# Attention schedule rebuilt: paired generators replaced by a step-indexed software pipeline with split-out Q preparation and a deferred PV epilogue

A Trainium2 kernel in raw Bass, reviewed for correctness before it was run.

## The reference

~~~python
import numpy as np
import jax
import jax.numpy as jnp
def _softmax(x, axis=-1):
    return jax.nn.softmax(x, axis=axis)
def _gelu(x):
    return jax.nn.gelu(x, approximate=True)
def _silu(x):
    return jax.nn.silu(x)
def _sigmoid(x):
    return jax.nn.sigmoid(x)
def _layernorm(x, axis=-1, eps=1e-05):
    m = jnp.mean(x, axis=axis, keepdims=True)
    v = jnp.var(x, axis=axis, keepdims=True)
    return (x - m) / jnp.sqrt(v + eps)
def _scatter_add(tgt, idx, src, axis=0):
    return tgt.at[idx].add(src)
def _segment_sum(src, seg, n):
    return jax.ops.segment_sum(src, seg, n)
kernel_name = 'mk_adaln_d2_jaxref_r8_0a9a56'
def setup_inputs(seed: int=0):
    np.random.seed(seed)
    _w = jnp.asarray
    def _L0_attn_setup():
        import jax, jax.numpy as jnp
        import numpy as np
        B, T, D, H = (2, 256, 128, 16)
        key = jax.random.key(seed)
        k0, k1, k2, k3 = jax.random.split(key, 4)
        s = 0.02
        return {'x': jax.random.normal(k0, (B, T, D), dtype=jnp.float32), 'Wqkv': jax.random.normal(k1, (3 * D, D), dtype=jnp.float32) * s, 'Wout': jax.random.normal(k2, (D, D), dtype=jnp.float32) * s, 'bout': jax.random.normal(k3, (D,), dtype=jnp.float32) * s}
    _L0_attn_in = _L0_attn_setup()
    def _L0_ffn_setup():
        import jax, jax.numpy as jnp
        import numpy as np
        B, T, D, F, E = (2, 128, 128, 512, 8)
        EPS = 1e-06
        key = jax.random.key(seed)
        k = jax.random.split(key, 5)
        scale = 0.02
        return {'x': jax.random.normal(k[0], (B, T, D), dtype=jnp.float32), 'rms_w': jnp.ones((D,), dtype=jnp.float32), 'gate_w': jax.random.normal(k[1], (E, D), dtype=jnp.float32) * scale, 'W1': jax.random.normal(k[2], (E, D, F), dtype=jnp.float32) * scale, 'b1': jnp.zeros((E, F), dtype=jnp.float32), 'W2': jax.random.normal(k[3], (E, F, D), dtype=jnp.float32) * scale, 'b2': jnp.zeros((E, D), dtype=jnp.float32)}
    _L0_ffn_in = _L0_ffn_setup()
    _L0_c = _w((lambda *s: np.random.randn(*s).astype(np.float32) * 0.05)(4, 128))
    _L0_wmod = _w((lambda *s: np.random.randn(*s).astype(np.float32) * 0.05)(128, 6 * 128) * 128 ** (-0.5))
    def _L1_attn_setup():
        import jax, jax.numpy as jnp
        import numpy as np
        B, S, H, NH, P = (1, 256, 128, 16, 2)
        D = H // NH
        SCALE = 1.0 / np.sqrt(D).astype(np.float32)
        def _lin(x, W, b):
            return x @ W + b
        def _split_heads(x):
            return x.reshape(*x.shape[:-2], x.shape[-2], NH, D).swapaxes(-3, -2)
        def _merge_heads(x):
            return x.swapaxes(-3, -2).reshape(*x.shape[:-3], x.shape[-2], H)
        key = jax.random.key(seed)
        ks = jax.random.split(key, 20)
        w = lambda k, i, o: jax.random.normal(k, (i, o), jnp.float32) * 0.02
        inp = {'hidden_states': jax.random.normal(ks[0], (B, S, H), jnp.float32), 'past_states': jax.random.normal(ks[1], (P, B, S, H), jnp.float32), 'Wq': w(ks[2], H, H), 'bq': jnp.zeros((H,), jnp.float32), 'Wk': w(ks[3], H, H), 'bk': jnp.zeros((H,), jnp.float32), 'Wv': w(ks[4], H, H), 'bv': jnp.zeros((H,), jnp.float32), 'Wo': w(ks[5], H, H), 'bo': jnp.zeros((H,), jnp.float32), 'Wrq': w(ks[6], H, H), 'brq': jnp.zeros((H,), jnp.float32), 'Wrk': w(ks[7], H, H), 'brk': jnp.zeros((H,), jnp.float32), 'Wrv': w(ks[8], H, H), 'brv': jnp.zeros((H,), jnp.float32), 'Wg': w(ks[9], 2 * H, H), 'bg': jnp.zeros((H,), jnp.float32)}
        return inp
    _L1_attn_in = _L1_attn_setup()
    def _L1_ffn_setup():
        import jax, jax.numpy as jnp
        import numpy as np
        B, T, D, F, E, TOP_K = (2, 256, 128, 512, 8, 2)
        INIT = 0.02
        key = jax.random.key(seed)
        k0, k1, k2, k3, k4 = jax.random.split(key, 5)
        x = jax.random.normal(k0, (B, T, D), dtype=jnp.float32)
        Wg = jax.random.normal(k1, (D, E), dtype=jnp.float32) * INIT
        W1 = jax.random.normal(k2, (E, D, F), dtype=jnp.float32) * INIT
        W3 = jax.random.normal(k3, (E, D, F), dtype=jnp.float32) * INIT
        W2 = jax.random.normal(k4, (E, F, D), dtype=jnp.float32) * INIT
        return {'x': x, 'Wg': Wg, 'W1': W1, 'W3': W3, 'W2': W2}
    _L1_ffn_in = _L1_ffn_setup()
    _L1_c = _w((lambda *s: np.random.randn(*s).astype(np.float32) * 0.05)(4, 128))
    _L1_wmod = _w((lambda *s: np.random.randn(*s).astype(np.float32) * 0.05)(128, 6 * 128) * 128 ** (-0.5))
    _d = {'L0_attn_x': _L0_attn_in['x'], 'L0_attn_Wqkv': _L0_attn_in['Wqkv'], 'L0_attn_Wout': _L0_attn_in['Wout'], 'L0_attn_bout': _L0_attn_in['bout'], 'L0_ffn_rms_w': _L0_ffn_in['rms_w'], 'L0_ffn_gate_w': _L0_ffn_in['gate_w'], 'L0_ffn_W1': _L0_ffn_in['W1'], 'L0_ffn_b1': _L0_ffn_in['b1'], 'L0_ffn_W2': _L0_ffn_in['W2'], 'L0_ffn_b2': _L0_ffn_in['b2'], 'L0_c': _L0_c, 'L0_wmod': _L0_wmod, 'L1_attn_past_states': _L1_attn_in['past_states'], 'L1_attn_Wq': _L1_attn_in['Wq'], 'L1_attn_bq': _L1_attn_in['bq'], 'L1_attn_Wk': _L1_attn_in['Wk'], 'L1_attn_bk': _L1_attn_in['bk'], 'L1_attn_Wv': _L1_attn_in['Wv'], 'L1_attn_bv': _L1_attn_in['bv'], 'L1_attn_Wo': _L1_attn_in['Wo'], 'L1_attn_bo': _L1_attn_in['bo'], 'L1_attn_Wrq': _L1_attn_in['Wrq'], 'L1_attn_brq': _L1_attn_in['brq'], 'L1_attn_Wrk': _L1_attn_in['Wrk'], 'L1_attn_brk': _L1_attn_in['brk'], 'L1_attn_Wrv': _L1_attn_in['Wrv'], 'L1_attn_brv': _L1_attn_in['brv'], 'L1_attn_Wg': _L1_attn_in['Wg'], 'L1_attn_bg': _L1_attn_in['bg'], 'L1_ffn_Wg': _L1_ffn_in['Wg'], 'L1_ffn_W1': _L1_ffn_in['W1'], 'L1_ffn_W3': _L1_ffn_in['W3'], 'L1_ffn_W2': _L1_ffn_in['W2'], 'L1_c': _L1_c, 'L1_wmod': _L1_wmod}
    _x0 = _d['L0_attn_x']
    _d['L0_attn_x'] = jax.random.normal(jax.random.fold_in(jax.random.key(seed), 1), (4, 512, 128), dtype=_x0.dtype)
    del _x0
    return _d
def reference(L0_attn_x, L0_attn_Wqkv, L0_attn_Wout, L0_attn_bout, L0_ffn_rms_w, L0_ffn_gate_w, L0_ffn_W1, L0_ffn_b1, L0_ffn_W2, L0_ffn_b2, L0_c, L0_wmod, L1_attn_past_states, L1_attn_Wq, L1_attn_bq, L1_attn_Wk, L1_attn_bk, L1_attn_Wv, L1_attn_bv, L1_attn_Wo, L1_attn_bo, L1_attn_Wrq, L1_attn_brq, L1_attn_Wrk, L1_attn_brk, L1_attn_Wrv, L1_attn_brv, L1_attn_Wg, L1_attn_bg, L1_ffn_Wg, L1_ffn_W1, L1_ffn_W3, L1_ffn_W2, L1_c, L1_wmod):
    def _L0_attn_ref(x, Wqkv, Wout, bout):
        import jax, jax.numpy as jnp
        import numpy as np
        B, T, D, H = (2, 256, 128, 16)
        b, t, d = x.shape
        h = H
        dh = d // h
        qkv = x @ Wqkv.T
        q, k, v = jnp.split(qkv, 3, axis=-1)
        def merge_heads(z):
            return z.reshape(b, t, h, dh).transpose(0, 2, 1, 3)
        q, k, v = map(merge_heads, (q, k, v))
        scale = dh ** (-0.5)
        dots = jnp.einsum('bhid,bhjd->bhij', q, k) * scale
        causal_mask = jnp.triu(jnp.ones((t, t), dtype=bool), 1)
        dots = jnp.where(causal_mask, -jnp.inf, dots)
        attn = jax.nn.softmax(dots, axis=-1)
        out = jnp.einsum('bhij,bhjd->bhid', attn, v)
        out = out.transpose(0, 2, 1, 3).reshape(b, t, d)
        return out @ Wout.T + bout
    def _L0_ffn_ref(x, rms_w, gate_w, W1, b1, W2, b2):
        import jax, jax.numpy as jnp
        import numpy as np
        B, T, D, F, E = (2, 128, 128, 512, 8)
        EPS = 1e-06
        ms = jnp.mean(x * x, axis=-1, keepdims=True)
        xn = x * jax.lax.rsqrt(ms + EPS) * rms_w
        logits = jnp.einsum('btd,ed->bte', xn, gate_w)
        scores = jax.nn.softmax(logits, axis=-1)
        top1_idx = jnp.argmax(scores, axis=-1)
        top1_score = jnp.max(scores, axis=-1)
        out = jnp.zeros_like(xn)
        for e in range(E):
            h = jax.nn.silu(jnp.einsum('btd,df->btf', xn, W1[e]) + b1[e])
            ye = jnp.einsum('btf,fd->btd', h, W2[e]) + b2[e]
            out = jnp.where((top1_idx == e)[..., None], ye, out)
        return out * top1_score[..., None]
    def _L1_attn_ref(hidden_states, past_states, Wq, bq, Wk, bk, Wv, bv, Wo, bo, Wrq, brq, Wrk, brk, Wrv, brv, Wg, bg):
        import jax, jax.numpy as jnp
        import numpy as np
        B, S, H, NH, P = (1, 256, 128, 16, 2)
        D = H // NH
        SCALE = 1.0 / np.sqrt(D).astype(np.float32)
        def _lin(x, W, b):
            return x @ W + b
        def _split_heads(x):
            return x.reshape(*x.shape[:-2], x.shape[-2], NH, D).swapaxes(-3, -2)
        def _merge_heads(x):
            return x.swapaxes(-3, -2).reshape(*x.shape[:-3], x.shape[-2], H)
        q = _split_heads(_lin(hidden_states, Wq, bq))
        k = _split_heads(_lin(hidden_states, Wk, bk))
        v = _split_heads(_lin(hidden_states, Wv, bv))
        scores = jnp.einsum('bhsd,bhtd->bhst', q, k) * SCALE
        attn = jax.nn.softmax(scores, axis=-1)
        ctx = jnp.einsum('bhst,bhtd->bhsd', attn, v)
        output = _lin(_merge_heads(ctx), Wo, bo)
        rq = _split_heads(_lin(output, Wrq, brq))
        rk = _split_heads(_lin(past_states, Wrk, brk))
        rv = _split_heads(_lin(past_states, Wrv, brv))
        rscores = jnp.einsum('bhsd,pbhtd->pbhst', rq, rk) * SCALE
        rattn = jax.nn.softmax(rscores, axis=-1)
        rctx = jnp.einsum('pbhst,pbhtd->pbhsd', rattn, rv)
        recursive_output = _merge_heads(rctx).mean(axis=0)
        gate = jax.nn.sigmoid(_lin(jnp.concatenate([output, recursive_output], axis=-1), Wg, bg))
        output = output * (1.0 - gate) + recursive_output * gate
        return output
    def _L1_ffn_ref(x, Wg, W1, W3, W2):
        import jax, jax.numpy as jnp
        import numpy as np
        B, T, D, F, E, TOP_K = (2, 256, 128, 512, 8, 2)
        INIT = 0.02
        Bb, Tt, Dd = x.shape
        xf = x.reshape(-1, Dd)
        logits = xf @ Wg
        top_v, top_i = jax.lax.top_k(logits, TOP_K)
        top_w = jax.nn.softmax(top_v, axis=-1)
        h1 = jnp.einsum('nd,edf->enf', xf, W1)
        h3 = jnp.einsum('nd,edf->enf', xf, W3)
        y = jnp.einsum('enf,efd->end', jax.nn.silu(h1) * h3, W2)
        y = jnp.transpose(y, (1, 0, 2))
        sel = jnp.take_along_axis(y, top_i[:, :, None], axis=1)
        out = jnp.sum(sel * top_w[:, :, None], axis=1)
        return out.reshape(Bb, Tt, Dd)
    x = L0_attn_x
    mod = (_silu(L0_c) @ L0_wmod).reshape(L0_c.shape[0], 6, 1, -1)
    sa, ca, ga, sb, cb, gb = (mod[:, 0], mod[:, 1], mod[:, 2], mod[:, 3], mod[:, 4], mod[:, 5])
    ga = (2 * (ga >= 0) - 1) * jnp.maximum(jnp.abs(ga), 0.25)
    gb = (2 * (gb >= 0) - 1) * jnp.maximum(jnp.abs(gb), 0.25)
    h = _layernorm(x, axis=-1) * (1 + ca) + sa
    x = x + ga * _L0_attn_ref(h, L0_attn_Wqkv, L0_attn_Wout, L0_attn_bout)
    h = _layernorm(x, axis=-1) * (1 + cb) + sb
    x = x + gb * _L0_ffn_ref(h, L0_ffn_rms_w, L0_ffn_gate_w, L0_ffn_W1, L0_ffn_b1, L0_ffn_W2, L0_ffn_b2)
    mod = (_silu(L1_c) @ L1_wmod).reshape(L1_c.shape[0], 6, 1, -1)
    sa, ca, ga, sb, cb, gb = (mod[:, 0], mod[:, 1], mod[:, 2], mod[:, 3], mod[:, 4], mod[:, 5])
    ga = (2 * (ga >= 0) - 1) * jnp.maximum(jnp.abs(ga), 0.25)
    gb = (2 * (gb >= 0) - 1) * jnp.maximum(jnp.abs(gb), 0.25)
    h = _layernorm(x, axis=-1) * (1 + ca) + sa
    x = x + ga * _L1_attn_ref(h, L1_attn_past_states, L1_attn_Wq, L1_attn_bq, L1_attn_Wk, L1_attn_bk, L1_attn_Wv, L1_attn_bv, L1_attn_Wo, L1_attn_bo, L1_attn_Wrq, L1_attn_brq, L1_attn_Wrk, L1_attn_brk, L1_attn_Wrv, L1_attn_brv, L1_attn_Wg, L1_attn_bg)
    h = _layernorm(x, axis=-1) * (1 + cb) + sb
    x = x + gb * _L1_ffn_ref(h, L1_ffn_Wg, L1_ffn_W1, L1_ffn_W3, L1_ffn_W2)
    return x
_drawn_inputs = setup_inputs
def setup_inputs(seed=0):
    import zlib
    import numpy as np
    out = dict(_drawn_inputs(seed))
    spreads = {'L0_ffn_rms_w': (1.0, 0.6),
     'L0_ffn_b1': (0.0, 0.8),
     'L0_ffn_b2': (0.0, 0.8),
     'L1_attn_bq': (0.0, 0.8),
     'L1_attn_bk': (0.0, 0.8),
     'L1_attn_bv': (0.0, 0.8),
     'L1_attn_bo': (0.0, 0.678),
     'L1_attn_brq': (0.0, 0.8),
     'L1_attn_brk': (0.0, 0.8),
     'L1_attn_brv': (0.0, 0.616),
     'L1_attn_bg': (0.0, 0.8)}
    factors = {'L0_attn_Wqkv': 8.0,
     'L0_attn_Wout': 8.0,
     'L0_attn_bout': 8.0,
     'L0_ffn_gate_w': 8.0,
     'L0_ffn_W1': 8.0,
     'L0_ffn_W2': 8.0,
     'L0_c': 7.614,
     'L0_wmod': 8.0,
     'L1_attn_past_states': 8.0,
     'L1_attn_Wq': 8.0,
     'L1_attn_Wk': 8.0,
     'L1_attn_Wv': 8.0,
     'L1_attn_Wo': 8.0,
     'L1_attn_Wrq': 8.0,
     'L1_attn_Wrk': 8.0,
     'L1_attn_Wrv': 8.0,
     'L1_attn_Wg': 8.0,
     'L1_ffn_Wg': 8.0,
     'L1_ffn_W1': 8.0,
     'L1_ffn_W3': 8.0,
     'L1_ffn_W2': 8.0,
     'L1_c': 2.999,
     'L1_wmod': 3.061}
    for name, (base, spread) in spreads.items():
        noise = np.random.default_rng([zlib.crc32(name.encode()), seed]).standard_normal(out[name].shape)
        drawn = base * np.exp(spread * noise) if base else spread * noise
        out[name] = jnp.asarray(drawn.astype(out[name].dtype))
    for name, factor in factors.items():
        out[name] = (out[name] * factor).astype(out[name].dtype)
    return out
~~~

## The kernel before

This version passed the check below.

Parts that the change does not touch are left out, as marked.

~~~python
from contextlib import ExitStack
import concourse.bass as bass
from concourse import mybir
F32 = mybir.dt.float32
F32R = mybir.dt.float32r
BF16 = mybir.dt.bfloat16
I32 = mybir.dt.int32
U32 = mybir.dt.uint32
ALU = mybir.AluOpType
ACT = mybir.ActivationFunctionType
AX = mybir.AxisListType
NB, NT, D, H, DH = 4, 16, 128, 16, 8
F, E = 512, 8
SCALE = DH ** -0.5
HI = -4096
QKW = 1040
def call(method, *args, **kw):
    return method, args, kw
class Queues:
    ENGINES = ("pe", "dve", "act", "pool", "sp")
    def __init__(self, nc, ctx):
        self.nc, self.ctx = nc, ctx
        self.items = {e: [] for e in self.ENGINES}
        self.sems = {e: ctx.enter_context(nc.semaphore("s_" + e)) for e in self.ENGINES}
        self.count = {}
    def put(self, eng, fn, *waits, sig=True):
        if sig:
            self.count[eng] = self.count.get(eng, 0) + 1
        self.items[eng].append((flat(waits), fn, eng if sig else None, 1))
        return (eng, self.count.get(eng, 0))
    def dma(self, eng, sem, fn, *waits):
        if sem not in self.sems:
            self.sems[sem] = self.ctx.enter_context(self.nc.semaphore("d_" + sem))
        self.count[sem] = self.count.get(sem, 0) + 16
        self.items[eng].append((flat(waits), fn, sem, 16))
        return (sem, self.count[sem])
    def now(self, *engs):
        return [(e, self.count[e]) for e in engs if self.count.get(e)]
    def emit(self, name, eng):
        seen = {}
        for waits, fn, sem, k in self.items[name]:
            need = {}
            for s, v in waits:
                need[s] = max(need.get(s, 0), v)
            for s, v in need.items():
                if seen.get(s, 0) < v:
                    eng.wait_ge(self.sems[s], v)
                    seen[s] = v
            if fn is None:
                continue
            method, args, kw = fn
            ins = method(*args, **kw)
            if sem is not None:
                ins.then_inc(self.sems[sem], k)
def flat(waits):
    out = []
    for w in waits:
        if isinstance(w, list):
            out += flat(w)
        elif w is not None:
            out.append(w)
    return out
def drive(*gens):
    gens = [g for g in gens if g is not None]
    while gens:
        for g in list(gens):
            try:
                next(g)
            except StopIteration:
                gens.remove(g)
def program(nc, d):
    with ExitStack() as ctx:
        Q = Queues(nc, ctx)
        base = (nc.sbuf_base + 63) // 64 * 64
        top = [base]
        def at(name, shape, dt, off):
            return nc.alloc_sbuf_tensor_at(name, shape, dt, offset=off)
        def sb(name, shape, dt=F32):
            n = 4 if dt != BF16 else 2
            for s in shape[1:]:
                n *= s
            off = top[0]
            top[0] = (off + n + 63) // 64 * 64
            return at(name, shape, dt, off)
        def ps(name, n):
            return ctx.enter_context(nc.psum_tensor(name, [128, n], F32))
        misc = ps("misc", 512)
        pv = ps("pv", 512)
# ... lines 89 to 99 left out
        modT = [sb(f"modT{l}", [128, 6, 4]) for l in range(2)]
        modB = [[sb(f"modB{l}{b}", [128, 512 - 256 * l]) for b in range(NB)] for l in range(2)]
        sgn = sb("sgn", [128, 256])
        wqkv = [sb(f"wqkv{l}", [128, 384]) for l in range(2)]
# ... lines 104 to 126 left out
        QK = [sb(f"QK{i}", [128, 4, QKW]) for i in range(2)]
        Va = [sb(f"Va{i}", [128, 4, H, 32]) for i in range(2)]
        Kbd = [sb(f"Kbd{i}", [128, 4, 512], F32R) for i in range(3)]
        Ksb = [sb(f"Ksb{i}", [128, 512], F32R) for i in range(2)]
        Qa = [sb(f"Qa{i}", [128, 512], F32R) for i in range(2)]
        Qb = [sb(f"Qb{i}", [128, 512], F32R) for i in range(2)]
        Et = [sb(f"Et{i}", [128, 2, 512]) for i in range(4)]
        PVs = [sb(f"PVs{i}", [128, 512]) for i in range(2)]
        M = [sb(f"M{i}", [128, 4, 4, 2]) for i in range(2)]
        R = sb("R", [128, 4, 4])
# ... lines 137 to 143 left out
        RV = sb("RV", [128, 4, H, 32])
# ... lines 145 to 197 left out
        S = {"misc": [], "pv": [], "mx": [[], []], "st": [[], []], "E": [[] for _ in range(4)],
# ... lines 199 to 204 left out
        def dve(fn, *w):
            return Q.put("dve", fn, *w)
        def act(fn, *w):
            return Q.put("act", fn, *w)
        def pool(fn, *w):
# ... lines 210 to 221 left out
        def modulation(l):
# ... lines 223 to 231 left out
            for b in range(NB):
# ... lines 233 to 244 left out
                if l == 0:
                    t_modB[l][b] = dve(call(nc.vector.tensor_scalar, m[:, 384:512], m[:, 384:512], 1.0, None,
                                                                      ALU.add), s)
                yield
        drive(modulation(0))
        drive(modulation(1))
        done = Q.now("pe")
        load("w1", W1[:, :, :], d["L0W1"].rearrange("e p f -> p e f"), done)
        load("w2", W2[:, :, :, :].rearrange("p e c n -> p (e c) n"),
             d["L0W2"].rearrange("e (c p) n -> p (e c) n", p=128), done)
        def ln_stats(waits, eps):
            tok = []
            for t in range(NT):
                tok.append(dve(call(nc.vector.bn_stats, stats[:, t, :], x[:, t, :]), waits(t)))
            for t in range(NT):
                a = dve(call(nc.vector.bn_aggr, mv[:, t, :], stats[:, t, :]), tok[t], S.get("mv"))
            a = dve(call(nc.vector.tensor_scalar, rstd[:, :, :], mv[:, :, 1:2], eps, None, ALU.add), a)
            a = act(call(nc.scalar.activation, rstd[:, :, :], rstd[:, :, :], ACT.Sqrt), a)
            return dve(call(nc.vector.reciprocal, rstd[:, :, :], rstd[:, :, :]), a)
        def split_q(buf, src, n, waits):
            q = QK[buf]
            def v(o):
                return q[:, 0:n, 0:512].rearrange("p t (h r) -> p t h r", r=32)[:, :, :, o:o + 8]
            s = src.rearrange("p (t h r) -> p t h r", t=n, r=8)
            a = []
            for t in range(n):
                h = dve(call(nc.vector.tensor_scalar, v(0)[:, t].bitcast(I32), s[:, t].bitcast(I32), HI, None,
                                                       ALU.bitwise_and), waits)
                a.append(dve(call(nc.vector.tensor_tensor, v(8)[:, t], s[:, t], v(0)[:, t], ALU.subtract), h))
            c = pool(call(nc.gpsimd.tensor_copy, v(16), v(0)), h, waits)
            z = pool(call(nc.gpsimd.memset, v(24)[:, :, :, 0:4], 0.0), waits)
            return a[-1], [a[-1], c, z]
        def prep_qkv(l, b, k, lnt):
            buf = k % 2
            a = None
            for t in range(4):
                n = 4 * b + t
                a = dve(call(nc.vector.tensor_scalar, xh[:, t * 128:(t + 1) * 128], x[:, n, :], mv[:, n, 0:1],
                                                            rstd[:, n, :], ALU.subtract, ALU.mult), lnt, S["xh"])
            yield
            tok = transposes(lambda t: xh[:, t * 128:(t + 1) * 128], 4, a)
            S["xh"] = [tok]
            a = dve(call(nc.vector.tensor_scalar, hT[:, :], misc[:, :], modT[l][:, 1, b:b + 1], modT[l][:, 0, b:b + 1],
                                              ALU.mult, ALU.add), tok, t_modT[l], S["hT"])
            S["misc"] = [a]
            yield
            q, v = QK[buf], Va[buf]
            for t in range(4):
                w = S["misc"]
# ... lines 294 to 298 left out
                def qk(o, t=t):
                    return q[:, t, :].rearrange("p (two n) -> p two n", two=2)[:, :, 0:512] \
                        .rearrange("p two (h r) -> p two h r", r=32)[:, :, :, o:o + 8]
                s = misc[:, 0:256].rearrange("p (two h r) -> p two h r", two=2, r=8)
                h = dve(call(nc.vector.tensor_scalar, qk(0).bitcast(I32), s.bitcast(I32), HI, None,
                                                              ALU.bitwise_and), tok, S["QK"][buf])
                lo = dve(call(nc.vector.tensor_tensor, qk(8), s, qk(0), ALU.subtract), h)
                vv = dve(call(nc.vector.tensor_copy,
                    v[:, t, :, 0:8], misc[:, 256:384].rearrange("p (h r) -> p h r", r=8)), tok, S["V"][buf])
                S["misc"] = [lo, vv]
                yield
            S["hT"] = [tok]
            q4 = q[:, :, 0:512].rearrange("p t (h r) -> p t h r", r=32)
            k4 = q[:, :, 512:1024].rearrange("p t (h r) -> p t h r", r=32)
            c = pool(call(nc.gpsimd.tensor_copy, q4[:, :, :, 16:24], q4[:, :, :, 0:8]), h, S["QK"][buf])
            c = pool(call(nc.gpsimd.tensor_copy, k4[:, :, :, 0:8], k4[:, :, :, 8:16]), h, S["QK"][buf])
            c = pool(call(nc.gpsimd.memset, q4[:, :, :, 24:28], 0.0), S["QK"][buf])
            S["QK"][buf] = [lo, c]
            S["V"][buf] = [vv]
            S["rdy", k] = [lo, c, vv]
        units = []
        def kprep(u):
            kind, k, b, g = units[u]
            if kind == "rec":
                return None
            q, i, i3 = QK[k % 2], u % 2, u % 3
            tok = transposes(lambda t: q[:, t, 512 + g * 128:512 + (g + 1) * 128], 4, S["rdy", k])
            S["QK"][k % 2].append(tok)
            a = act(call(nc.scalar.activation, Ksb[i][:, :], misc[:, :], ACT.Copy), tok, S["Ksb"][i])
            S["misc"] = [a]
            for j in range(4):
                r = slice(32 * j, 32 * j + 32)
                t = Q.dma("sp", f"kbd{i3}", call(nc.sync.dma_start, Kbd[i3][r, j, :].bitcast(F32), Ksb[i][r, :].bitcast(F32)),
                          a, S["Kbd"][i3])
            S["Ksb"][i] = [t]
            S["kbd", u] = t
        def front(u):
            kind, k, b, g = units[u]
            i = u % 2
            rec, causal = kind == "rec", kind == "L0"
            q = QK[k % 2]
            qt = [q[:, t, g * 128:(g + 1) * 128] for t in range(4)]
            tok = transposes(lambda t: qt[t], 4, S["rdy", k])
            a = act(call(nc.scalar.activation, Qa[i][:, :], misc[:, :], ACT.Copy), tok, S["Qa"][i])
            S["misc"] = [a]
            yield
            kb = RKbd[:, g] if rec else Kbd[u % 3]
            kt = S["rkbd"] if rec else S["kbd", u]
            red = None
            for t in range(4):
                n = 128 * (t + 1) if causal else 512
                for j in range(4):
                    m = mx[S["mi"] % 2]
                    free = S["mx"][S["mi"] % 2]
                    tok = pe(call(nc.tensor.matmul,
                        m[:, 0:n], Qa[i][:, t * 128:(t + 1) * 128], kb[:, j, 0:n], start=True, stop=True),
                        free, a, kt, sig=not causal)
                    if causal:
                        tok = pe(call(nc.tensor.matmul, m[:, n - 128:n], identb[:, :], maskb[:, :],
                                                              start=False, stop=True, skip_group_check=True),
                                 t_idb, t_mkb, sig=True)
                    if rec:
                        red = dve(call(nc.vector.tensor_reduce,
                            M[i][:, t, j, :], m[:, :].rearrange("p (two n) -> p two n", two=2), AX.X, ALU.max),
                            tok, S["M"][i])
                    else:
                        red = dve(call(nc.vector.tensor_reduce,
                            M[i][:, t, j, 0:1], m[:, 0:n], AX.X, ALU.max), tok, S["M"][i])
                    S["mx"][S["mi"] % 2] = [red]
                    S["mi"] += 1
                    if j % 2:
                        yield
                if t == 1 and u + 1 < len(units) and S.get(("rdy", units[u + 1][1])) is not None:
                    kprep(u + 1)
            S["Qa"][i] = [tok]
            npp = 2 if rec else 1
            for p in range(npp):
                mc = q[:, :, g * 128:(g + 1) * 128].rearrange("p t (j r) -> p t j r", r=32)
                def col(c, mc=mc, p=p):
                    return mc[:, :, :, 24 + 2 * p + c]
                mp = M[i][:, :, :, p]
                h = dve(call(nc.vector.tensor_scalar, col(0).bitcast(I32), mp.bitcast(I32), HI, None,
                                                                  ALU.bitwise_and), red, S["rdy", k])
                lo = dve(call(nc.vector.tensor_tensor, col(1), mp, col(0), ALU.subtract), h)
            S["M"][i] = [lo]
            yield
            tok = transposes(lambda t: qt[t], 4, lo)
            S["QK"][k % 2].append(tok)
            a = act(call(nc.scalar.activation, Qb[i][:, :], misc[:, :], ACT.Copy), tok, S["Qb"][i])
            S["misc"] = [a]
            S["qb", u] = a
        def back(u):
            kind, k, b, g = units[u]
            i = u % 2
            rec, causal = kind == "rec", kind == "L0"
            v = RV if rec else Va[k % 2]
            vt = S["rv"] if rec else S["rdy", k]
            kb = RKbd[:, g] if rec else Kbd[u % 3]
            pend = None
            pvt = None
            def do_pv(c, es, q0):
                tok = None
                first = c == 0 or (rec and c == 2)
                last = c == 3 or (rec and c == 1)
                for j in range(4):
                    et, ei = es[j // 2]
                    tok = pe(call(nc.tensor.matmul,
                        pv[32 * j:32 * j + 32, q0:512], v[:, c, 4 * g + j, :], Et[ei][:, j % 2, q0:512],
                        start=first, stop=last, skip_group_check=True), et, vt, S["pv"] if first else None,
                        sig=(j % 2 == 1))
                    if j % 2:
                        S["E"][ei] = [tok]
                return tok
            def finish(p, tok):
                a = act(call(nc.scalar.activation, PVs[p][:, :], pv[:, :], ACT.Copy), tok, S["PVs"][p])
                S["pv"] = [a]
                tok = transposes(lambda t: PVs[p][:, t * 128:(t + 1) * 128], 4, a)
                S["PVs"][p] = [tok]
                m4 = misc[:, :].rearrange("p (t j r) -> p t j r", t=4, r=32)
                r = dve(call(nc.vector.reciprocal, R[:, :, :], m4[:, :, :, 8]), tok, S["R"])
                o = Ot[k % 4][:, :, 32 * g:32 * g + 32].rearrange("p t (j r) -> p t j r", r=8)
                tmp = Otmp[:, :, :].rearrange("p t (j r) -> p t j r", r=8)
                second = rec and p == 1
                dst = tmp if second else o
                r1 = R[:, :, :].unsqueeze(3).broadcast_to([128, 4, 4, 8])
                a = dve(call(nc.vector.tensor_tensor, dst, m4[:, :, :, 0:8], r1, ALU.mult), r, S["Ot"][k % 4])
                S["R"] = [a]
                S["misc"] = [a]
                if second:
                    a = dve(call(nc.vector.tensor_tensor, o, o, tmp, ALU.add), a)
                S["o", k, g] = a
            for c in range(4):
                q0 = 128 * c if causal else 0
                es = []
                for pr in range(2):
                    si, ei = S["si"] % 2, S["ei"] % 4
                    S["si"] += 1
                    S["ei"] += 1
                    for jj in range(2):
                        j = 2 * pr + jj
                        last = jj == 1 and not causal
                        tok = pe(call(nc.tensor.matmul,
                            st[si][:, jj * 512 + q0:jj * 512 + 512], kb[:, j, c * 128:(c + 1) * 128], Qb[i][:, q0:512],
                            start=True, stop=True), S["st"][si], S["qb", u], sig=last)
                        if causal:
                            tok = pe(call(nc.tensor.matmul,
                                st[si][:, jj * 512 + q0:jj * 512 + q0 + 128], maskb[:, :], identb[:, :],
                                start=False, stop=True, skip_group_check=True), sig=(jj == 1))
                    a = act(call(nc.scalar.activation,
                        Et[ei][:, :, q0:512], st[si][:, :].rearrange("p (j n) -> p j n", j=2)[:, :, q0:512],
                        ACT.Exp, scale=SCALE), tok, S["E"][ei])
                    S["st"][si] = [a]
                    es.append((a, ei))
                    yield
                if c == 3:
                    S["Qb"][i] = [tok]
                    if not rec:
                        S["Kbd"][u % 3] = [tok]
                if pend is not None:
                    pvt = do_pv(*pend)
                    if rec and pend[0] == 1:
                        finish(0, pvt)
                pend = (c, es, q0)
            yield
            pvt = do_pv(*pend)
            if not rec:
                S["V"][k % 2].append(pvt)
            yield
            finish(1 if rec else i, pvt)
        def all_of(k):
            return [S["o", k, g] for g in range(4)]
        def residual(l, b, src, w, which):
            gm = modB[l][b][:, which * 128:(which + 1) * 128].unsqueeze(1).broadcast_to([128, 4, 128])
            tmp = oT[:, :].rearrange("p (t n) -> p t n", t=4)
            a = dve(call(nc.vector.tensor_tensor, tmp, src.rearrange("p (t n) -> p t n", t=4), gm, ALU.mult),
                    w, t_modB[l][b])
            xx = x[:, 4 * b:4 * b + 4, :]
            return a, dve(call(nc.vector.tensor_tensor, xx, xx, tmp, ALU.add), a)
        def project(lhs, wt, bias, waits, bw):
            for t in range(4):
                sl = slice(t * 128, (t + 1) * 128)
                pe(call(nc.tensor.matmul, misc[:, sl], ones1[:, :], bias[:, :], start=True, stop=False),
                   S["misc"], t_ones, bw)
                for n, (lt, w) in enumerate(zip(lhs, wt)):
                    tok = pe(call(nc.tensor.matmul, misc[:, sl], lt[:, sl], w, start=False,
                                                                        stop=(n == len(lhs) - 1)),
                             waits, sig=(t == 3 and n == len(lhs) - 1))
            return tok
        def epi0(b, k):
            o = Ot[k % 4]
            tok = transposes(lambda t: o[:, t, :], 4, all_of(k))
            S["Ot"][k % 4] = [tok]
            a = act(call(nc.scalar.activation, oT[:, :], misc[:, :], ACT.Copy), tok, S["oT"])
            S["misc"] = [a]
            yield
            tok = project([oT], [wo[0][:, :]], bo[0], [a, ld["wo0"]], ld["bo0"])
            a, z = residual(0, b, misc[:, :], [tok], 0)
            S["misc"] = [a]
            S["oT"] = [z]
            S["x", b] = z
        def epi_self(b, k, k2):
            o, p = Ot[k % 4], b % 2
            tok = transposes(lambda t: o[:, t, :], 4, all_of(k))
            S["Ot"][k % 4] = [tok]
            a = act(call(nc.scalar.activation, oT[:, :], misc[:, :], ACT.Copy), tok, S["oT"])
            S["misc"] = [a]
            yield
            tok = project([oT], [wo[1][:, :]], bo[1], [a, ld["wo1"]], ld["bo1"])
            S["oT"] = [tok]
            a = act(call(nc.scalar.activation, outs[p][:, :], misc[:, :], ACT.Copy), tok, S["outs"][p])
            S["misc"] = [a]
            yield
            tok = transposes(lambda t: outs[p][:, t * 128:(t + 1) * 128], 4, a)
            a2 = act(call(nc.scalar.activation, outT[p][:, :], misc[:, :], ACT.Copy), tok, S["outT"][p])
            S["misc"] = [a2]
            S["out", b] = [a, a2]
            yield
            tok = project([outT[p]], [wrq[:, :]], brq, [a2, ld["wrq"]], ld["brq"])
            a, r = split_q(k2 % 2, misc[:, :], 4, [tok] + S["QK"][k2 % 2])
            S["misc"] = [a]
            S["QK"][k2 % 2] = list(r)
            S["rdy", k2] = r
        def epi_rec(b, k):
            o, p = Ot[k % 4], b % 2
            tok = transposes(lambda t: o[:, t, :], 4, all_of(k))
            a = act(call(nc.scalar.activation, oT[:, :], misc[:, :], ACT.Copy, scale=0.5), tok, S["oT"])
            S["misc"] = [a]
            yield
            tok = project([outT[p], oT], [wg[:, 0, :], wg[:, 1, :]], bg, [a, S["out", b], ld["wg"]], ld["bg"])
            S["outT"][p] = [tok]
            a = act(call(nc.scalar.activation, oT[:, :], misc[:, :], ACT.Tanh, scale=0.5), tok)
            S["misc"] = [a]
            yield
            a = dve(call(nc.vector.tensor_scalar, oT[:, :], oT[:, :], 0.5, 0.5, ALU.mult, ALU.add), a)
            of = o[:, :, :].rearrange("p t n -> p (t n)")
            m = dve(call(nc.vector.scalar_tensor_tensor, of, of, 0.5, outs[p][:, :], ALU.mult, ALU.subtract),
                    all_of(k), S["out", b], tok)
            a = pool(call(nc.gpsimd.tensor_tensor, oT[:, :], oT[:, :], of, ALU.mult), a, m)
            S["Ot"][k % 4] = [a]
            a = pool(call(nc.gpsimd.tensor_tensor, oT[:, :], oT[:, :], outs[p][:, :], ALU.add), a)
            S["outs"][p] = [a]
            yield
            a, z = residual(1, b, oT[:, :], [a], 0)
            S["oT"] = [z]
            S["x", b] = z
        def pairs(extra):
            n = len(units)
            for u in range(n + 1):
                ex = extra.get(u, [])
                if u < n and ("kbd", u) not in S and units[u][0] != "rec":
                    kprep(u)
                drive(front(u) if u < n else None, back(u - 1) if u else None, *ex)
        lnt = ln_stats(lambda t: ld[f"x{t // 4}"], 1e-5)
        units[:] = [("L0", b, b, g) for b in range(NB) for g in range(4)]
        drive(prep_qkv(0, 0, 0, lnt))
        extra = {}
        for b in range(NB):
            if b + 1 < NB:
                extra.setdefault(4 * b + 1, []).append(prep_qkv(0, b + 1, b + 1, lnt))
            if b + 1 < NB:
                extra.setdefault(4 * b + 6, []).append(epi0(b, b))
        pairs(extra)
        drive(epi0(3, 3))
        def ffn(l):
            every = Q.now("pe", "dve", "act", "pool", "sp")
            lnt = ln_stats(lambda t: [S["x", b] for b in range(NB)], 1e-5)
            a = None
            for n in range(NT):
                a = dve(call(nc.vector.tensor_scalar, fh[:, n, :], x[:, n, :], mv[:, n, 0:1], rstd[:, n, :],
                                                       ALU.subtract, ALU.mult), lnt, every)
            S["mv"] = [a]
            if l == 0:
                for b in range(NB):
                    f4 = fh[:, 4 * b:4 * b + 4, :]
                    cb = modB[l][b][:, 384:512].unsqueeze(1).broadcast_to([128, 4, 128])
                    sbm = modB[l][b][:, 256:384].unsqueeze(1).broadcast_to([128, 4, 128])
                    a = dve(call(nc.vector.tensor_tensor, f4, f4, cb, ALU.mult), a, t_modB[l][b])
                    a = dve(call(nc.vector.tensor_tensor, f4, f4, sbm, ALU.add), a)
                m = []
                f = None
                for n in range(NT):
                    f = act(call(nc.scalar.activation, fsq[:, :], fh[:, n, :], ACT.Square,
                                                        accum_out=ms[:, n:n + 1]), a, every, f)
                f = dve(call(nc.vector.tensor_scalar, ms[:, :], ms[:, :], 1.0 / D, 1e-6, ALU.mult, ALU.add), f)
                f = act(call(nc.scalar.activation, ms[:, :], ms[:, :], ACT.Sqrt), f)
                f = dve(call(nc.vector.reciprocal, ms[:, :], ms[:, :]), f)
                for n in range(NT):
                    a = dve(call(nc.vector.tensor_scalar, fh[:, n, :], fh[:, n, :], ms[:, n:n + 1], None, ALU.mult), f)
            for b in range(NB):
                tok = transposes(lambda t, b=b: fh[:, 4 * b + t, :], 4, a)
                dst = xnT[:, b * 512:(b + 1) * 512]
                if l == 0:
                    z = dve(call(nc.vector.tensor_scalar, dst, misc[:, :], rmsw[:, 0:1], None, ALU.mult),
                            tok, ld["rms"])
                else:
                    z = dve(call(nc.vector.tensor_scalar,
                        dst, misc[:, :], modT[1][:, 5, b:b + 1], modT[1][:, 4, b:b + 1], ALU.mult, ALU.add), tok)
# ... lines 596 to 608 left out
            def col(t, i):
                return t[:, :, i:i + 1].broadcast_to([128, NT, E])
            g = dve(call(nc.vector.tensor_tensor, wgt[:, :, :], io, col(ixf, 0), ALU.is_equal), g, ld["iota"])
            if l == 0:
                h = dve(call(nc.vector.tensor_tensor, ex[:, :, :], lg[:, :, :], col(mx8, 0), ALU.subtract), g)
                h = act(call(nc.scalar.activation, ex[:, :, :], ex[:, :, :], ACT.Exp), h)
                h = dve(call(nc.vector.tensor_reduce, sm[:, :], ex[:, :, :], AX.X, ALU.add), h)
                h = dve(call(nc.vector.reciprocal, sm[:, :], sm[:, :]), h)
                s1 = sm[:, :].unsqueeze(2).broadcast_to([128, NT, E])
                wt = dve(call(nc.vector.tensor_tensor, wgt[:, :, :], wgt[:, :, :], s1, ALU.mult), h)
            else:
                h = dve(call(nc.vector.tensor_tensor, oh2[:, :, :], io, col(ixf, 1), ALU.is_equal), g)
                h = dve(call(nc.vector.tensor_tensor, sm[:, :], mx8[:, :, 1], mx8[:, :, 0], ALU.subtract), h)
                h = act(call(nc.scalar.activation, sm[:, :], sm[:, :], ACT.Exp), h)
                s1 = sm[:, :].unsqueeze(2).broadcast_to([128, NT, E])
                i = dve(call(nc.vector.tensor_tensor, oh2[:, :, :], oh2[:, :, :], s1, ALU.mult), h)
# ... lines 625 to 630 left out
            bfree = [S["mx"][0], S["mx"][1]]
            sfree = [list(S["st"][0]), list(S["st"][0]), list(S["st"][1]), list(S["st"][1])]
            hfree, gfree = [[], []], [[], []]
            last = {n: az for n in range(NT)}
            it = 0
            si = 0
            for ee in range(E):
                for tb in range(NB):
                    hb = hbuf[it % 2]
                    hts = []
# ... lines 641 to 668 left out
                    for t in range(4):
# ... lines 670 to 674 left out
                        for f in range(4):
                            tok = pe(call(nc.tensor.matmul,
                                bk[:, sl], hb[:, f, sl], W2[:, ee, f, :], start=(l == 1 and f == 0), stop=(f == 3)),
                                hts, bfree[it % 2], ld["w2" if l == 0 else "l1w2"], sig=(f == 3 and t == 3))
                    hfree[it % 2] = [tok]
                    for t in range(4):
# ... lines 681 to 688 left out
            S["st"] = [sfree[0] + sfree[1], sfree[2] + sfree[3]]
            for b in range(NB):
                gm = modB[l][b][:, 128:256].unsqueeze(1).broadcast_to([128, 4, 128])
                ac = acc[:, 4 * b:4 * b + 4, :]
# ... lines 693 to 695 left out
        ffn(0)
        every = Q.now("pe", "dve", "act", "pool", "sp")
        for i in range(2):
            a = pool(call(nc.gpsimd.memset, QK[i][:, :, :], 0.0), every)
            S["QK"][i] = [pool(call(nc.gpsimd.memset,
                QK[i][:, :, 512:1024].rearrange("p t (h r) -> p t h r", r=32)[:, :, :, 24:26], -1.0), a)]
            a = pool(call(nc.gpsimd.memset, Va[i][:, :, :, :], 0.0), every)
            S["V"][i] = [pool(call(nc.gpsimd.memset, Va[i][:, :, :, 8:9], 1.0), a)]
# ... lines 704 to 708 left out
        for key in ("xh", "hT", "oT", "R"):
            S[key] = list(every)
        for key in ("Ksb", "Qa", "Qb", "PVs", "M", "outs", "outT"):
            S[key] = [list(every), list(every)]
        S["E"] = [list(every) for _ in range(4)]
        S["Ot"] = [list(every) for _ in range(4)]
        for k in [k for k in S if isinstance(k, tuple) and k[0] in ("rdy", "kbd", "qb", "o")]:
            del S[k]
        tp = Q.dma("sp", "past", call(nc.sync.dma_start,
            xh[:, :].rearrange("p (s n) -> p s n", s=4),
            d["past"].rearrange("q o (c p) n -> p (q o c) n", p=128)), every)
        tok = transposes(lambda t: xh[:, t * 128:(t + 1) * 128], 4, tp)
        S["xh"] = [tok]
        a = act(call(nc.scalar.activation, hT[:, :], misc[:, :], ACT.Copy), tok, S["hT"])
        S["misc"] = [a]
        kq = QK[1]
        k4 = kq[:, :, 512:1024].rearrange("p t (h r) -> p t h r", r=32)
        for t in range(4):
# ... lines 727 to 731 left out
            h = dve(call(nc.vector.tensor_scalar, k4[:, t, :, 8:16].bitcast(I32), s.bitcast(I32), HI, None,
                                                        ALU.bitwise_and), tok, S["QK"][1])
            lo = dve(call(nc.vector.tensor_tensor, k4[:, t, :, 16:24], s, k4[:, t, :, 8:16], ALU.subtract), h)
            vv = dve(call(nc.vector.tensor_copy, RV[:, t, :, 0:8], misc[:, 128:256].rearrange(
# ... lines 736 to 742 left out
        for g in range(4):
            tok = transposes(lambda t, g=g: kq[:, t, 512 + g * 128:512 + (g + 1) * 128], 4, lo, c)
            i = g % 2
            a = act(call(nc.scalar.activation, Ksb[i][:, :], misc[:, :], ACT.Copy), tok, S["Ksb"][i])
            S["misc"] = [a]
            for j in range(4):
                r = slice(32 * j, 32 * j + 32)
                t = Q.dma("sp", f"rkbd{i}", call(nc.sync.dma_start,
                    RKbd[r, g, j, :].bitcast(F32), Ksb[i][r, :].bitcast(F32)),
                          a, t_rk0)
            S["Ksb"][i] = [t]
        S["rkbd"] = [S["Ksb"][0][0], S["Ksb"][1][0]]
        c = pool(call(nc.gpsimd.memset, k4[:, :, :, 24:26], -1.0), tok)
        c = pool(call(nc.gpsimd.memset, k4[:, :, :, 26:28], 0.0), c)
        S["QK"][1] = [c]
        lnt = ln_stats(lambda t: [S["x", b] for b in range(NB)], 1e-5)
        seq = [("self", 0), ("self", 1), ("rec", 0), ("self", 2), ("rec", 1), ("self", 3), ("rec", 2), ("rec", 3)]
        units[:] = [(kind, k, b, g) for k, (kind, b) in enumerate(seq) for g in range(4)]
        drive(prep_qkv(1, 0, 0, lnt))
        extra = {}
        where = {s: k for k, s in enumerate(seq)}
        for k, (kind, b) in enumerate(seq):
            if k:
                ex = epi_self(b, where["self", b], k) if kind == "rec" else prep_qkv(1, b, k, lnt)
                extra.setdefault(4 * (k - 1) + 1, []).append(ex)
            if kind == "rec" and k + 1 < len(seq):
                extra.setdefault(4 * (k + 1) + 2, []).append(epi_rec(b, k))
        pairs(extra)
        drive(epi_rec(3, 7))
        every = Q.now("pe", "dve", "act", "pool", "sp")
        for key, out, src in (("l1w1", W1[:, :, :], d["L1W1"].rearrange("e p f -> p e f")),
                              ("l1w3", W3[:, :, :], d["L1W3"].rearrange("e p f -> p e f")),
                              ("l1w2", W2[:, :, :, :].rearrange("p e c n -> p (e c) n"),
                               d["L1W2"].rearrange("e (c p) n -> p (e c) n", p=128))):
            ld[key] = Q.dma("sp", "ld_" + key, call(nc.sync.dma_start, out, src), every)
        ffn(1)
        tok = None
        for b in range(NB):
            tok = Q.dma("sp", "out", call(nc.sync.dma_start,
                d["out"][b].rearrange("(t p) n -> p t n", p=128), x[:, 4 * b:4 * b + 4, :]), S["x", b])
        Q.items["sp"].append(([tok], None, None, 0))
        block = ctx.enter_context(nc.Block())
        @block.sync
        def _(e):
            Q.emit("sp", e)
        @block.gpsimd
        def _(e):
            Q.emit("pool", e)
        @block.scalar
        def _(e):
            Q.emit("act", e)
        @block.tensor
        def _(e):
# ... lines 796 to 799 left out
def kernel(**inputs):
# ... lines 801 to 804 left out
    def order(w):
        return np.ascontiguousarray(np.concatenate([w[:, 128 * i:128 * i + 128] for i in (0, 1, 2, 5, 3, 4)], axis=1))
    q = np.arange(128)
    arrays = {
# ... lines 809 to 812 left out
        "ident": np.eye(128, dtype=np.float32),
        "mask": np.where(q[None, :] > q[:, None], -1e30, 0.0).astype(np.float32),
        "iota8": np.tile(np.arange(8, dtype=np.float32), (128, 1)),
        "wqkv0": a["L0_attn_Wqkv"].T,
# ... lines 817 to 842 left out
    for name, v in arrays.items():
        host["in_" + name] = np.ascontiguousarray(v)
        aps[name] = nc.dram_tensor("in_" + name, v.shape, mybir.dt.from_np(v.dtype), kind="ExternalInput").ap()
    aps["out"] = nc.dram_tensor("out_0", (4, 512, 128), mybir.dt.float32, kind="ExternalOutput").ap()
    program(nc, aps)
    r = run(nc, [host], core_ids=[0])
    return r.results[0]["out_0"]
~~~

## The change

The change replaces the unit-by-unit pairing of `front(u)` with `back(u-1)` by one global step clock, `play`, on which every unit starts its stages at fixed offsets: `kprep` at 8u+1, `qprep` at 8u+3, `front` at 8u+5 and `back` at 8u+17. The first Q transpose moves out of `front` into `qprep`, and the transpose and normalisation after PV move into `finish2`, queued through `later` two steps after the PSUM copy. Layer-0 and layer-1 projections and epilogues get explicit start steps, so the in-order engine queues see more independent work between dependent instructions. The arithmetic and the buffers stay the same.

~~~diff
--- before.py
+++ after.py
@@ -60,15 +60,20 @@
         elif w is not None:
             out.append(w)
     return out
 def drive(*gens):
-    gens = [g for g in gens if g is not None]
-    while gens:
-        for g in list(gens):
+    play({0: list(gens)}, [])
+def play(starts, later):
+    active, n = [], 0
+    while active or later or any(k >= n for k in starts):
+        active += starts.get(n, []) + later
+        later.clear()
+        for g in list(active):
             try:
                 next(g)
             except StopIteration:
-                gens.remove(g)
+                active.remove(g)
+        n += 1
 def program(nc, d):
     with ExitStack() as ctx:
         Q = Queues(nc, ctx)
         base = (nc.sbuf_base + 63) // 64 * 64
@@ -319,9 +324,9 @@
         units = []
         def kprep(u):
             kind, k, b, g = units[u]
             if kind == "rec":
-                return None
+                return
             q, i, i3 = QK[k % 2], u % 2, u % 3
             tok = transposes(lambda t: q[:, t, 512 + g * 128:512 + (g + 1) * 128], 4, S["rdy", k])
             S["QK"][k % 2].append(tok)
             a = act(call(nc.scalar.activation, Ksb[i][:, :], misc[:, :], ACT.Copy), tok, S["Ksb"][i])
@@ -331,18 +336,23 @@
                 t = Q.dma("sp", f"kbd{i3}", call(nc.sync.dma_start, Kbd[i3][r, j, :].bitcast(F32), Ksb[i][r, :].bitcast(F32)),
                           a, S["Kbd"][i3])
             S["Ksb"][i] = [t]
             S["kbd", u] = t
+            yield
+        def qprep(u):
+            kind, k, b, g = units[u]
+            i, q = u % 2, QK[k % 2]
+            tok = transposes(lambda t: q[:, t, g * 128:(g + 1) * 128], 4, S["rdy", k])
+            S["qa", u] = act(call(nc.scalar.activation, Qa[i][:, :], misc[:, :], ACT.Copy), tok, S["Qa"][i])
+            S["misc"] = [S["qa", u]]
+            yield
         def front(u):
             kind, k, b, g = units[u]
             i = u % 2
             rec, causal = kind == "rec", kind == "L0"
             q = QK[k % 2]
             qt = [q[:, t, g * 128:(g + 1) * 128] for t in range(4)]
-            tok = transposes(lambda t: qt[t], 4, S["rdy", k])
-            a = act(call(nc.scalar.activation, Qa[i][:, :], misc[:, :], ACT.Copy), tok, S["Qa"][i])
-            S["misc"] = [a]
-            yield
+            a = S["qa", u]
             kb = RKbd[:, g] if rec else Kbd[u % 3]
             kt = S["rkbd"] if rec else S["kbd", u]
             red = None
             for t in range(4):
@@ -367,10 +377,8 @@
                     S["mx"][S["mi"] % 2] = [red]
                     S["mi"] += 1
                     if j % 2:
                         yield
-                if t == 1 and u + 1 < len(units) and S.get(("rdy", units[u + 1][1])) is not None:
-                    kprep(u + 1)
             S["Qa"][i] = [tok]
             npp = 2 if rec else 1
             for p in range(npp):
                 mc = q[:, :, g * 128:(g + 1) * 128].rearrange("p t (j r) -> p t j r", r=32)
@@ -411,15 +419,17 @@
                 return tok
             def finish(p, tok):
                 a = act(call(nc.scalar.activation, PVs[p][:, :], pv[:, :], ACT.Copy), tok, S["PVs"][p])
                 S["pv"] = [a]
+                later.append(finish2(p, a, p == 1 and rec))
+            def finish2(p, a, second):
+                yield
                 tok = transposes(lambda t: PVs[p][:, t * 128:(t + 1) * 128], 4, a)
                 S["PVs"][p] = [tok]
                 m4 = misc[:, :].rearrange("p (t j r) -> p t j r", t=4, r=32)
                 r = dve(call(nc.vector.reciprocal, R[:, :, :], m4[:, :, :, 8]), tok, S["R"])
                 o = Ot[k % 4][:, :, 32 * g:32 * g + 32].rearrange("p t (j r) -> p t j r", r=8)
                 tmp = Otmp[:, :, :].rearrange("p t (j r) -> p t j r", r=8)
-                second = rec and p == 1
                 dst = tmp if second else o
                 r1 = R[:, :, :].unsqueeze(3).broadcast_to([128, 4, 4, 8])
                 a = dve(call(nc.vector.tensor_tensor, dst, m4[:, :, :, 0:8], r1, ALU.mult), r, S["Ot"][k % 4])
                 S["R"] = [a]
@@ -462,9 +472,8 @@
             yield
             pvt = do_pv(*pend)
             if not rec:
                 S["V"][k % 2].append(pvt)
-            yield
             finish(1 if rec else i, pvt)
         def all_of(k):
             return [S["o", k, g] for g in range(4)]
         def residual(l, b, src, w, which):
@@ -540,26 +549,22 @@
             yield
             a, z = residual(1, b, oT[:, :], [a], 0)
             S["oT"] = [z]
             S["x", b] = z
-        def pairs(extra):
-            n = len(units)
-            for u in range(n + 1):
-                ex = extra.get(u, [])
-                if u < n and ("kbd", u) not in S and units[u][0] != "rec":
-                    kprep(u)
-                drive(front(u) if u < n else None, back(u - 1) if u else None, *ex)
+        later = []
+        def pipeline(prep):
+            starts = {}
+            for u in range(len(units)):
+                for at_, g in ((8 * u + 1, kprep(u)), (8 * u + 3, qprep(u)), (8 * u + 5, front(u)), (8 * u + 17, back(u))):
+                    starts.setdefault(at_, []).append(g)
+            for step, g in prep:
+                starts.setdefault(step, []).append(g)
+            play(starts, later)
         lnt = ln_stats(lambda t: ld[f"x{t // 4}"], 1e-5)
         units[:] = [("L0", b, b, g) for b in range(NB) for g in range(4)]
         drive(prep_qkv(0, 0, 0, lnt))
-        extra = {}
-        for b in range(NB):
-            if b + 1 < NB:
-                extra.setdefault(4 * b + 1, []).append(prep_qkv(0, b + 1, b + 1, lnt))
-            if b + 1 < NB:
-                extra.setdefault(4 * b + 6, []).append(epi0(b, b))
-        pairs(extra)
-        drive(epi0(3, 3))
+        pipeline([(32 * b - 12, prep_qkv(0, b, b, lnt)) for b in range(1, NB)]
+                 + [(32 * b + 53, epi0(b, b)) for b in range(NB)])
         def ffn(l):
             every = Q.now("pe", "dve", "act", "pool", "sp")
             lnt = ln_stats(lambda t: [S["x", b] for b in range(NB)], 1e-5)
             a = None
@@ -758,18 +763,17 @@
         lnt = ln_stats(lambda t: [S["x", b] for b in range(NB)], 1e-5)
         seq = [("self", 0), ("self", 1), ("rec", 0), ("self", 2), ("rec", 1), ("self", 3), ("rec", 2), ("rec", 3)]
         units[:] = [(kind, k, b, g) for k, (kind, b) in enumerate(seq) for g in range(4)]
         drive(prep_qkv(1, 0, 0, lnt))
-        extra = {}
         where = {s: k for k, s in enumerate(seq)}
+        prep = []
         for k, (kind, b) in enumerate(seq):
             if k:
-                ex = epi_self(b, where["self", b], k) if kind == "rec" else prep_qkv(1, b, k, lnt)
-                extra.setdefault(4 * (k - 1) + 1, []).append(ex)
-            if kind == "rec" and k + 1 < len(seq):
-                extra.setdefault(4 * (k + 1) + 2, []).append(epi_rec(b, k))
-        pairs(extra)
-        drive(epi_rec(3, 7))
+                prep.append((32 * k - 10, epi_self(b, where["self", b], k)) if kind == "rec" else
+                            (32 * k - 12, prep_qkv(1, b, k, lnt)))
+            if kind == "rec":
+                prep.append((32 * k + 58, epi_rec(b, k)))
+        pipeline(prep)
         every = Q.now("pe", "dve", "act", "pool", "sp")
         for key, out, src in (("l1w1", W1[:, :, :], d["L1W1"].rearrange("e p f -> p e f")),
                               ("l1w3", W3[:, :, :], d["L1W3"].rearrange("e p f -> p e f")),
                               ("l1w2", W2[:, :, :, :].rearrange("p e c n -> p (e c) n"),
~~~

## The check

The check is the build for the chip, then a run in the instruction-level simulator with its race detector on. The run must end, and the outputs must be finite and agree with the reference within bounds. The ways it can end:

A. it passes
B. a data race: two accesses to the same memory (SBUF, PSUM or DRAM) that nothing orders, a PSUM bank conflict among them
C. a semaphore race: a wait that different increments can meet, or an increment or clear that is not ordered with a wait and can change what the wait sees
D. deadlock or hang: instructions wait on each other for ever, whether the build finds the cycle, the simulator stops, or the run times out
E. NaN or inf turns up in an output or on the way
F. wrong values: finite, but they differ from the reference by more than the check allows
G. a read of memory that was never written or still holds another tile's data, or an access out of bounds
H. the build refuses the kernel: no space, an operand or instruction that the hardware rules do not allow, or a check of the builder such as low-precision accumulation
I. the chip stops the program with an error

## The review, before the run

Only the enqueue order changes. Each wait names a token that already exists, so the enqueue order is itself a legal execution order and a wait cycle cannot form. The danger is a token read from `S` before its latest user has recorded it. That would give a stale wait and a data race, or a KeyError at build.

**Step table, from the yields.**
- `front(u)` issues score matmuls at 8u+5..12, writes the max columns at 8u+13 and copies Qb at 8u+14.
- `back(u)` issues scores at 8u+17..24 and PV for c=0..3 at +21, +23, +25 and +26.
- `finish` runs at +26, plus +23 for `rec`. `finish2` yields once, so its body runs at +28, plus +25 for `rec`.

**Kbd, three slots (the tightest).** `back(u-3)` records `S["Kbd"][u % 3] = [tok]` at 8(u-3)+25 = 8u+1. `kprep(u)` reads it at that same step. `active` keeps start order, and `back(u-3)` entered at 8u-7, so it runs first. With the order reversed, the DMA would overwrite K while PE still reads it. This place deserves the least trust, but the list order closes it.

**`kbd{i3}` semaphore.** Four DMAs add 64, and every wait is for the full total. The next four wait on `back`'s token, which follows PE's wait on the earlier total.

**Et, four slots.** Each unit uses eight, so the ring stays aligned. At 8u+25 `back(u)` runs `do_pv` for c=2 and updates E[0] and E[1]. `back(u+1)` then takes Et[0] in the same step, later in the list. E[2] and E[3] are recorded at 8u+26 and reused from 8u+27.

**pv bank.** The ACT copy is recorded at 8u+26, and the next unit's first `do_pv` comes at 8u+29. For `rec`, the copy at +23 precedes the c=2 start at +25. Both wait on `S["pv"]`.

**PVs.** `S["PVs"][p]` is now set two steps after the copy. The nearest reuse is a `rec` unit's `finish(0)` at 8u+31, against `finish2` at 8u+25.

**Qa, Qb, M.** `qprep(u)` at 8u+3 follows `front(u-2)`'s record at 8u-3. Qb is written at 8u+14, after `back(u-2)`'s record at 8u+9. M alternates on u%2 and was recorded at 8u-3.

**QK and Va.** For k, prep writes from 32k-10 and `epi_self` writes QK at 32k-7. The last front two batches back ends at 32k-26, and its last PV is recorded at 32k-14. `qprep` adds no token to `S["QK"]`, but its unit's later `front` transpose does, and PE is in order. `qprep(u+1)` at 8u+11 precedes the matmuls at 8u+12, and `red` waits on those before DVE writes the max columns.

**misc bank.** Every transpose or projection and its evacuation sit between yields, ending in an `S["misc"]` assignment. `finish2` keeps transpose, reciprocal and multiply together.

**Epilogues.**
- `S["o", k, 3]` exists at 32k+52. `epi0` starts at 32k+53 and `epi_rec` at 32k+58.
- `epi_self` starts at 54, 118, 182 and 214, with inputs ready at 52, 84, 148 and 212.
- oT windows are 54–57, 118–121, 122–125, 182–185, 186–189, 214–217, 250–253 and 282–285, all disjoint.
- `outs`/`outT` parity 0 is freed at 122–125 before reuse at 182. Parity 1 is freed at 186–189 before reuse at 214.
- `Ot[k % 4]` is released before batch k+4 writes it: 54 against 153, 118 against 188, 124 against 217, 182 against 249.

**Keys and control.** `rdy` is set by 32k-6, before `kprep` at 32k+1. `qa` is set before `front`, and `qb` at 8u+14 before +17. Stale layer-0 `qa` entries are overwritten. `play` drains `later` before it ends, so both `finish2` calls run. `second` is now passed as `p == 1 and rec`, the old value.

**Numerics, shapes, space.** Operands, accumulation flags and allocations are unchanged.

The remaining doubt is buffer aliasing in the left-out lines.

Chances: A 88%, B 5%, C 2%, D 1%, E 0.5%, F 1.5%, G 1%, H 0.8%, I 0.2%.
Forecast: A

## The result

The version passed the check.

## An earlier try

An earlier version of this change gave wrong values:

~~~text
output 0 (4, 512, 128): relative error 9.628e-01 (under 2e-2 is asked for); farthest at (1, 393, 10): 9.06090259552002 for -7.88221549987793
~~~

From that version to this one:

~~~diff
--- before.py
+++ after.py
@@ -548,27 +548,27 @@
             S["outs"][p] = [a]
             yield
             a, z = residual(1, b, oT[:, :], [a], 0)
             S["oT"] = [z]
             S["x", b] = z
         later = []
         def pipeline(prep):
             starts = {}
             for u in range(len(units)):
-                for at_, g in ((8 * u, kprep(u)), (8 * u + 3, qprep(u)), (8 * u + 5, front(u)), (8 * u + 17, back(u))):
+                for at_, g in ((8 * u + 1, kprep(u)), (8 * u + 3, qprep(u)), (8 * u + 5, front(u)), (8 * u + 17, back(u))):
                     starts.setdefault(at_, []).append(g)
             for step, g in prep:
                 starts.setdefault(step, []).append(g)
             play(starts, later)
         lnt = ln_stats(lambda t: ld[f"x{t // 4}"], 1e-5)
         units[:] = [("L0", b, b, g) for b in range(NB) for g in range(4)]
         drive(prep_qkv(0, 0, 0, lnt))
-        pipeline([(32 * b - 24, prep_qkv(0, b, b, lnt)) for b in range(1, NB)]
+        pipeline([(32 * b - 12, prep_qkv(0, b, b, lnt)) for b in range(1, NB)]
                  + [(32 * b + 53, epi0(b, b)) for b in range(NB)])
         def ffn(l):
             every = Q.now("pe", "dve", "act", "pool", "sp")
             lnt = ln_stats(lambda t: [S["x", b] for b in range(NB)], 1e-5)
             a = None
             for n in range(NT):
                 a = dve(call(nc.vector.tensor_scalar, fh[:, n, :], x[:, n, :], mv[:, n, 0:1], rstd[:, n, :],
                                                        ALU.subtract, ALU.mult), lnt, every)
             S["mv"] = [a]
@@ -763,21 +763,21 @@
         lnt = ln_stats(lambda t: [S["x", b] for b in range(NB)], 1e-5)
         seq = [("self", 0), ("self", 1), ("rec", 0), ("self", 2), ("rec", 1), ("self", 3), ("rec", 2), ("rec", 3)]
         units[:] = [(kind, k, b, g) for k, (kind, b) in enumerate(seq) for g in range(4)]
         drive(prep_qkv(1, 0, 0, lnt))
         where = {s: k for k, s in enumerate(seq)}
         prep = []
         for k, (kind, b) in enumerate(seq):
             if k:
                 prep.append((32 * k - 10, epi_self(b, where["self", b], k)) if kind == "rec" else
-                            (32 * k - 24, prep_qkv(1, b, k, lnt)))
+                            (32 * k - 12, prep_qkv(1, b, k, lnt)))
             if kind == "rec":
-                prep.append((32 * k + 54, epi_rec(b, k)))
+                prep.append((32 * k + 58, epi_rec(b, k)))
         pipeline(prep)
         every = Q.now("pe", "dve", "act", "pool", "sp")
         for key, out, src in (("l1w1", W1[:, :, :], d["L1W1"].rearrange("e p f -> p e f")),
                               ("l1w3", W3[:, :, :], d["L1W3"].rearrange("e p f -> p e f")),
                               ("l1w2", W2[:, :, :, :].rearrange("p e c n -> p (e c) n"),
                                d["L1W2"].rearrange("e (c p) n -> p (e c) n", p=128))):
             ld[key] = Q.dma("sp", "ld_" + key, call(nc.sync.dma_start, out, src), every)
         ffn(1)
         tok = None
~~~

## Which parts matter

Each of these was run through the same check:

- the change without its part at lines 341 to 372 (from `tok = transposes(lambda t: qt[t], 4, S["rdy", k])`) of the kernel before: passed the check

## Why

Every wait is built from tokens that exist at enqueue time, so a wait can only cover users already enqueued. The schedule therefore has to place each overwrite after the last reader of the old contents. The earlier try got this wrong in two places, which can be counted from the code.

**Va.** For unit u = 4k−5, the last group of batch k−2, `back` starts at 8u+17 = 32k−23. Its `do_pv` calls come at 32k−19, −17, −15 and −14. The last of these feeds `S["V"][k % 2].append(pvt)`. `prep_qkv` writes V from its third step to its sixth.
- With a start of 32k−12, those writes fall at 32k−10 to −7, after the record.
- With the earlier start of 32k−24, they fell at 32k−22 to −19, so V of batch k replaced the V that the last group of batch k−2 still needed.
- `S["V"][buf]` could not help, because that reader's token did not exist yet.
- The reader's own wait, `S["rdy", k]`, names the old batch.
- `S["misc"] = [lo, vv]` leads later PE work to wait for the write. The result is an ordered read of the wrong data, which fits finite wrong values rather than a race.

In layer 0 this hits batches 0 and 1. In layer 1 it hits the self units of batches 1 and 2.

**oT.** The earlier try started `epi_rec` at 32k+54 and `epi_self` at 32k−10. Both give step 118 (k=2 and k=4) and step 182 (k=4 and k=6).
- Both generators copy into `oT` in their first step and read it only after a `yield`, so the recursive projection read the self context.
- `S["oT"]` is set only after the projection, so the second writer saw a stale token.
- `project` waits on `S["misc"]`, which was the second ACT copy, so again the wrong data was ordered.

With +58 the two generators run at 118–121 and 122–125, then at 182–185 and 186–189.

The farthest element of the failed run is in batch 1, which both faults touch. The edits were made together, so no run shows how much each contributed.

**Kbd.** Moving `kprep` from 8u to 8u+1 makes it see the token from `S["Kbd"][u % 3] = [tok]`. By the count, 8u was probably harmless. The last score matmuls of `back(u-3)` are enqueued at 8u, ahead of `kprep`'s transposes on PE, and the DMA waits on the ACT copy of those transposes. That edit alone was not run.

**Q preparation.** `qprep(u)` runs at 8u+3, `front(u)` starts at 8u+5 and takes `a = S["qa", u]`. The run without the part at lines 341 to 372 passed. There `qprep` still runs, but `front` repeats the transpose and yields once more, so Qb is recorded at 8u+15, still before `back` at 8u+17. Its `kprep(u + 1)` call only creates a generator and does nothing. The split is therefore not needed for correct results, and `front` has at least one step of slack.

**Deferred epilogue.** `finish2` yields once and then does the transposes, reciprocal and multiply without another yield, so no other generator can take `misc` in between. Its `S["o", k, g]` for the last group lands at 32k+52, before `epi0` at 32k+53. An `epi0` start two steps earlier would look up a missing key; this was not run.

The evidence does not settle the left-out lines, `transposes` among them, or whether the new schedule is faster.

## On a chip

The pass leaves open whether the chip gives the same values and whether the new schedule is any faster; nothing shown was run on a chip. The Kbd argument relies on matmuls completing in program order, which the Trainium skill's TensorE page states for the hardware.

## The review in hindsight

The forecast was right. The steps that decided it are "For k, prep writes from 32k-10 and `epi_self` writes QK at 32k-7. The last front two batches back ends at 32k-26, and its last PV is recorded at 32k-14" and the list of disjoint oT windows. Those are the two places where the earlier try broke.

There are two real flaws. The review said a token read too early "would give a stale wait and a data race, or a KeyError at build". It left out a third outcome, which the earlier try points to: the write is enqueued ahead of the old reader, other waits order the two, and the reader gets finite wrong data.

It also named Kbd as the place deserving the least trust, saying "With the order reversed, the DMA would overwrite K while PE still reads it". At 8u+1 `back(u-3)` records its token and enqueues PV matmuls, which do not read Kbd. Its last score matmuls were enqueued at 8u, before `kprep`'s transposes, so PE order and the ACT copy already hold the DMA back. More of the doubt belonged on Va, where the write begins four steps after the last PV is recorded, and on oT, where `epi_rec` writes at 122, three steps after `epi_self` enqueues its last read at 119. Et is a place where the list order does decide: the c=2 PV of `back(u)` and the next write of the same slot by `back(u+1)` share step 8u+25.

## What to carry to other kernels

When a hand-built schedule is restructured around enqueue order, write down for every reused buffer the step of its last read and the step of its next write, and compare the two. A token covers only users already enqueued, so a producer started too early can overwrite live data in a fully ordered way, with finite wrong values and no race report. Single scratch buffers held across a yield, such as `oT` here, need disjoint windows for every pair of generators that use them.
